# A change to a kernel

A Trainium2 kernel in raw Bass. Each change is traced through the code before it is run; then its result is given, and at the end why.

## The inputs

From the reference program:

~~~python
kernel_name = 'mk_hybrid_d1_jaxref_r8_d2dd53'
~~~

The reference program's inputs, by name, type and shape:

~~~text
L0_attn_a_hidden_states: float32 [8, 256, 256]
L0_attn_a_W_in: float32 [4384, 256]
L0_attn_a_conv_w: float32 [2304, 4]
L0_attn_a_conv_b: float32 [2304]
L0_attn_a_dt_bias: float32 [32]
L0_attn_a_A_log: float32 [32]
L0_attn_a_D_param: float32 [32]
L0_attn_a_norm_w: float32 [2048]
L0_attn_a_W_out: float32 [256, 2048]
L0_attn_b_w_qkv: float32 [256, 768]
L0_attn_b_b_qkv: float32 [768]
L0_attn_b_w_out: float32 [256, 256]
L0_attn_b_b_out: float32 [256]
L0_ffn_gate_w: float32 [256, 32]
L0_ffn_w_gate: float32 [32, 256, 96]
L0_ffn_w_up: float32 [32, 256, 96]
L0_ffn_w_down: float32 [32, 96, 256]
~~~

## The kernel

This version passes the check below. Parts that the changes do not touch are left out, as marked.

~~~python
from contextlib import ExitStack
import concourse.bass as bass
from concourse import mybir
ALU = mybir.AluOpType
ACT = mybir.ActivationFunctionType
AXX = mybir.AxisListType.X
F32 = mybir.dt.float32
BF16 = mybir.dt.bfloat16
F16 = mybir.dt.float16
I32 = mybir.dt.int32
ds = bass.ds
P = 128
B, L, D = 8, 256, 256
T = B * L
NT = T // P
KD = D // P
TB = L // P
NORM_EPS = 1e-5
H, PH, N, TAPS = 32, 64, 128, 4
# ... lines 20 to 24 left out
HG = 8
NHG = H // HG
AH, HD = 16, 16
SCALE = HD ** -0.5
NEG = -1.0e30
E, FI, TOPK = 32, 96, 8
CAP = 2 * (T * TOPK // E)
FT = E * FI // P
GT_TOK = 512
NG = T // GT_TOK
PARTS = 3
X_SCALE = 1024.0
TOP = 2.0 ** 14
PASSES = ((0, 0), (0, 1), (1, 0))
EXPONENT = 0x7F800000
# ... lines 40 to 42 left out
    def sb(self, name, shape, dt=F32):
        return self.stack.enter_context(self.nc.sbuf_tensor(name, shape, dt))
    def sem(self, name):
        self.sems.append(self.stack.enter_context(self.nc.semaphore(name)))
        return self.sems[-1]
# ... lines 48 to 53 left out
def normalise(nc, tag, c, load=None):
    with ExitStack() as inner:
        ph = Core(nc, inner)
        st = ph.sb(tag + "_stats", [P, NT, 6])
# ... lines 58 to 69 left out
        high = ph.sem(tag + "_high")
# ... lines 71 to 128 left out
    nj = len(jobs)
    scale, unscale = c.sb(tag + "_scale", [P, nj]), c.sb(tag + "_unscale", [P, nj])
# ... lines 131 to 133 left out
        mx, most = p.sb(tag + "_max", [P, nj]), p.sb(tag + "_most", [P, nj])
        loaded = [p.sem(f"{tag}_loaded_{name}") for name, _, _ in jobs]
        (max_ready, most_ready, floor_ready, power_ready, inverse_ready, scale_ready, high_ready, low_ready) = (
            p.sem(f"{tag}_{n}") for n in ("max", "most", "floor", "power", "inverse", "scale", "high", "low"))
# ... lines 138 to 174 left out
def split_matmul(pe, out, w, x, start=True):
    for n, (i, j) in enumerate(PASSES):
        for k in range(KD):
            mm = pe.matmul(out, w(i, k), x(j, k), start=(start and n == 0 and k == 0),
                           stop=(n == len(PASSES) - 1 and k == KD - 1))
    return mm
# ... lines 181 to 193 left out
        undo = m.sb("undo_in", [P, 1])
# ... lines 195 to 306 left out
def mixer_loop(nc, c, w_in, w_out, nrm_w, conv_w, conv_b, d_row, dt_tok, loaded_in, loaded_out, cum_parts, ncum_parts, undo, p):
    PAIRS = [(XT, XT + 1)] + [(2 * i, 2 * i + 1) for i in range(XT // 2)]
    NP = len(PAIRS)
# ... lines 310 to 313 left out
    ES = 6
# ... lines 315 to 330 left out
    bank = c.bank
    (w_scaled, consts, pair_ready, tap_done, tap_dve, conv_done, silu_done, gate_ready, gate_done, g_ready, g_done,
     xturn_ready, xturn_done, turn_ready, turn_done, xdt_done, dx_done, e_ready, exp_done, m_dve, m_pool, y_done,
     y_added, gated, squared, out_ready, x_added, ss_ready, ms_ready, rs_ready) = (p.sem("mx_" + n) for n in (
         "w_scaled", "consts", "pair_ready", "tap_done", "tap_dve", "conv_done", "silu_done", "gate_ready",
         "gate_done", "g_ready", "g_done", "xturn_ready", "xturn_done", "turn_ready", "turn_done", "xdt_done",
         "dx_done", "e_ready", "exp_done", "m_dve", "m_pool", "y_done", "y_added", "gated", "squared", "out_ready",
         "x_added", "ss_ready", "ms_ready", "rs_ready"))
    rows = [p.sem("rows0"), p.sem("rows1")]
    START = {"xturn_done": 1, "turn_done": 2, "xdt_done": 2, "dx_done": 2, "e_ready": 12, "exp_done": 2, "y_done": 2,
             "y_added": 1, "gated": 1, "squared": 2, "out_ready": 2, "x_added": 1, "gate_done": 1, "m_pool": 1}
    (XTD, TD, XD, DX, ER, XP, YD, YA, GTD, SQ, OR, XA, GD, MP) = START.values()
# ... lines 343 to 394 left out
            def scores(b, tr):
                g, first = tr // 2, 4 * (tr % 2)
                if tr % 2 == 0:
                    pe.wait_ge(rows[g % 2], 64 * b + 32 * (g // 2 + 1))
                for n in range(3):
                    u = 3 * tr + n
                    pe.wait_ge(exp_done, EU * b + u - 1 + XP)
                    cols = bank[2 + u % 2][:, :].rearrange("p (j l) -> p j l", l=(L if n < 2 else P))[:, :, 0:P]
                    nj = 2 if n < 2 else 4
                    pe.matmul(cols, c.identb[:, :], c.before[:, :].unsqueeze(1).broadcast_to([P, nj, P]),
                              start=True, stop=False, skip_group_check=True)
                    for j in range(nj):
                        h = first + (2 * n + j if n < 2 else j)
                        lo, w = (0, L) if n < 2 else (P, P)
                        mm = pe.matmul(bank[2 + u % 2][:, j * w:(j + 1) * w], lrow[:, g % 2, h, lo:lo + P],
                                       rrow[:, g % 2, h, lo:lo + w], start=False, stop=True, skip_group_check=True)
                    mm.then_inc(e_ready, 1)
# ... lines 412 to 438 left out
            def project(b, t):
                if t == 0:
                    pe.wait_ge(y_added, NHG * (b + 1) + YA)
                pe.wait_ge(turn_done, XU * b + (t + 1) * NHG + TD)
                for ch in range(XT):
                    mm = pe.matmul(bank[4 + t][:, 0:D], gT[:, t, ch, :], w_out[:, ch, :],
                                   start=(ch == 0), stop=(ch == XT - 1))
                mm.then_inc(out_ready, 1)
            def turn(b, more):
                for tr in range(TR):
                    if tr + 1 < TR:
                        scores(b, tr + 1)
                    if more and tr < EARLY:
                        pair(b + 1, tr)
                    outputs(b, tr)
                for q in range(NHG):
                    if more and EARLY + q < NP:
                        pair(b + 1, EARLY + q)
                    g_turn(b, 0, q)
                for q in range(NHG):
                    g_turn(b, 1, q)
                    if more and q % 2:
                        gates(b + 1, q // 2)
                project(b, 0)
                if more:
                    gates(b + 1, 2)
                    gates(b + 1, 3)
                project(b, 1)
                if more:
                    for g in range(4, GU):
                        gates(b + 1, g)
                    b_times_c(b + 1)
                    for v in range(XU):
                        x_turn(b + 1, v)
                    scores(b + 1, 0)
# ... lines 474 to 515 left out
            def exps(b, tr):
                for u in range(3 * tr, 3 * tr + 3):
                    act.wait_ge(e_ready, EU * b + u + 1 + ER)
                    if u % 3 == 0:
                        act.wait_ge(y_done, TR * b + tr - 1 + YD)
                    act.activation(sc[:, u % ES, :], bank[2 + u % 2][:, :], ACT.Exp).then_inc(exp_done, 1)
# ... lines 522 to 604 left out
            def turn(b, more):
                for tr in range(TR):
                    if tr + 1 < TR:
                        decayed(b, tr + 1)
                    if tr % 2 == 0 and tr:
                        gating(b, tr // 2 - 1)
                gating(b, NHG - 1)
                pool.wait_ge(ms_ready, b + 1)
                pool.tensor_tensor(rs[:, :], ms[:, :], expo[:, :], ALU.pow).then_inc(rs_ready, 1)
                if more:
                    for v in range(XU):
                        d_times_x(b + 1, v)
                    decayed(b + 1, 0)
# ... lines 618 to 669 left out
            def turn(b, more):
                for tr in range(TR):
                    if tr + 1 < TR:
                        decayed(b, tr + 1)
                    if tr % 2 == 0 and tr:
                        add_y(b, tr // 2 - 1)
                    if more and tr < EARLY:
                        conv(b + 1, tr)
                add_y(b, NHG - 1)
                if more:
                    for u in range(EARLY, NP):
                        conv(b + 1, u)
                dve.wait_ge(squared, TB * NHG * (b + 1) + SQ)
                dve.reduce_sum(ms[:, :], ssp[:, :, :], axis=AXX).then_inc(ss_ready, 1)
                dve.wait_ge(ss_ready, b + 1)
                dve.tensor_scalar(ms[:, :], ms[:, :], 1.0 / INTER, NORM_EPS, ALU.mult, ALU.add).then_inc(ms_ready, 1)
                dve.wait_ge(rs_ready, b + 1)
                for t in range(TB):
                    dve.wait_ge(out_ready, TB * b + t + 1 + OR)
                    xt = c.x[:, ds(TB * b + t, 1), :].rearrange("p a d -> p (a d)")
                    dve.scalar_tensor_tensor(xt, bank[4 + t][:, 0:D], rs[:, t:t + 1], xt, ALU.mult, ALU.add).then_inc(x_added, 1)
                if more:
                    g_copy(b + 1)
                    for v in range(XU):
                        dt_times_x(b + 1, v)
                    decayed(b + 1, 0)
# ... lines 696 to 705 left out
def route(nc, c, tag, wT, w_router, undo_router, hidden_scale):
    with ExitStack() as inner:
        p = Core(nc, inner)
        sb, sem = (lambda n, *r: p.sb(f"{tag}_{n}", *r)), (lambda n: p.sem(f"{tag}_r_{n}"))
        bank = c.bank
        lgT = sb("lgT", [E, T])
        lg = sb("lg", [P, NT, E])
        top, tot, inv = sb("top", [P, NT]), sb("tot", [P, NT]), sb("inv", [P, NT])
        best, rest, pick = sb("best", [P, NT, TOPK]), sb("rest", [P, NT, E]), sb("pick", [P, NT, E])
        pickb = sb("pickb", [P, NT, E], BF16)
        parts, partsf = sb("parts", [P, NT, PARTS, E], BF16), sb("partsf", [P, NT, PARTS, E])
# ... lines 717 to 722 left out
        with nc.Block() as block:
            @block.tensor
            def _(pe):
# ... lines 726 to 728 left out
                for t in range(NT):
                    if t % 4 == 0:
                        pe.wait_ge(lgT_ready, t // 4 + 1)
                    mm = pe.transpose(bank[4][:, t * E:(t + 1) * E], lgT[:, t * P:(t + 1) * P], c.ident[0:E, 0:E])
# ... lines 733 to 735 left out
                for t in range(NT - 1):
                    mm = pe.matmul(bank[5][:, (t + 1) * E:], c.onesb[:, :],
# ... lines 738 to 741 left out
                for t in range(NT):
                    mm = pe.transpose(bank[t // 4][0:PARTS * E, (t % 4) * P:(t % 4 + 1) * P],
# ... lines 744 to 747 left out
            def _(act):
                for q in range(T // 512):
                    act.wait_ge(lg_ready, q + 1)
                    act.activation(lgT[:, q * 512:(q + 1) * 512], bank[q][0:E, :], ACT.Copy,
                                   scale=undo_router[0:E, 0:1]).then_inc(lgT_ready, 1)
# ... lines 753 to 801 left out
def experts(nc, c, tag, w_gate, w_up, w_down, w_router, k):
    with ExitStack() as inner:
# ... lines 804 to 806 left out
        bank = c.bank
        NS, AHEAD = 4, 2
        act_g = p.sb(tag + "_act", [P, NS, GT_TOK])
        hid = p.sb(tag + "_hid", [P, NS, 2, GT_TOK], F16)
        (gate_ready, up_ready, wide_ready, silu_done, prod_done, full_done, high_done, hid_done, hid_used, x_added) = (
            p.sem(f"{tag}_{n}") for n in ("gate", "up", "wide", "silu", "prod", "full", "high", "hid", "hid_used", "x_added"))
        SD, PD, FD, HD_, HU, XA = 2, 2, 2, NS, NS, 1
        with nc.Block() as block:
            @block.tensor
            def _(pe):
                pe.sem_inc(hid_used, HU)
                def up(g, j):
                    tok = ds(g * GT_TOK, GT_TOK)
# ... lines 820 to 828 left out
                def down(g, j):
# ... lines 830 to 832 left out
                    for t in range(GT_TOK // P):
                        for n, (iw, ih) in enumerate(PASSES):
                            mm = pe.matmul(bank[6 + t // 2][:, (t % 2) * D:(t % 2 + 1) * D],
                                           hid[:, j % NS, ih, t * P:(t + 1) * P], w_down[:, iw, j, :],
                                           start=(j == 0 and n == 0 and t % 2 == 0), stop=(j == FT - 1 and n == 2),
                                           skip_group_check=True)
# ... lines 839 to 853 left out
            def _(act):
# ... lines 855 to 859 left out
                def high(g, j):
# ... lines 861 to 876 left out
            def _(pool):
                pool.sem_inc(hid_done, HD_)
                with pool.Fori(0, NG) as g:
                    for j in range(FT):
                        pool.wait_ge(high_done, FT * g + j + 1)
                        pool.tensor_tensor(hid[:, j % NS, 1, :], act_g[:, j % NS, :], hid[:, j % NS, 0, :], ALU.subtract).then_inc(hid_done, 1)
            @block.vector
            def _(dve):
                dve.sem_inc(prod_done, PD)
                dve.sem_inc(full_done, FD)
                dve.sem_inc(x_added, XA)
# ... lines 888 to 894 left out
                def add(g):
                    dve.wait_ge(hid_used, FT * (g + 1) + HU)
                    for t in range(GT_TOK // P):
                        xt = c.x[:, ds(GT_TOK // P * g + t, 1), :].rearrange("p a d -> p (a d)")
                        ins = dve.scalar_tensor_tensor(xt, bank[6 + t // 2][:, (t % 2) * D:(t % 2 + 1) * D], k["out"], xt,
                                                       ALU.mult, ALU.add)
                    ins.then_inc(x_added, 1)
                for j in range(AHEAD):
                    product(0, j)
                with dve.Fori(0, NG - 1) as g:
                    for j in range(AHEAD, FT):
                        product(g, j)
                    for j in range(AHEAD):
                        product(g + 1, j)
                    add(g)
                for j in range(AHEAD, FT):
                    product(NG - 1, j)
# ... lines 912 to 1092 stand in the diff
    power, folded = m.sb("hidden_power", [P, 1]), m.sb("hidden_folded", [P, 1])
    undo_ready, both_ready, power_ready, inverse_ready, folded_ready, loaded = (
        m.sem("ec_" + n) for n in ("undo", "both", "power", "inverse", "folded", "loaded"))
    with nc.Block() as block:
        @block.sync
        def _(sp):
            sp.dma_start(c.spread[:, :], a["spread"]).then_inc(loaded, 16)
            sp.wait_ge(loaded, 16)
        @block.vector
        def _(dve):
            dve.tensor_scalar(undo[:, :], unscale[:, :], 1.0 / X_SCALE, None, ALU.mult).then_inc(undo_ready, 1)
            dve.tensor_tensor(both[:, :], unscale[:, 1:2], unscale[:, 2:3], ALU.mult).then_inc(both_ready, 1)
            dve.wait_ge(both_ready, 1)
            dve.tensor_scalar(power[:, :], both[:, :], (2 * D * TOP) ** 2 / 2.0 ** 15, None, ALU.mult).then_inc(power_ready, 1)
            dve.wait_ge(power_ready, 1)
            dve.reciprocal(hidden[:, :], power[:, :]).then_inc(inverse_ready, 1)
            dve.tensor_tensor(out[:, :], power[:, :], unscale[:, 3:4], ALU.mult).then_inc(inverse_ready, 1)
            dve.wait_ge(undo_ready, 1)
            dve.wait_ge(inverse_ready, 2)
            dve.tensor_tensor(folded[:, :], hidden[:, :], undo[:, 2:3], ALU.mult).then_inc(folded_ready, 1)
            dve.wait_ge(folded_ready, 1)
    return {"router": undo[:, 0:1], "gate": undo[:, 1:2], "hidden": folded[:, 0:1], "out": out[:, 0:1], "qkv": undo[:, 4:5]}
def build(nc, a, out):
    with ExitStack() as stack:
        c = Core(nc, stack)
        c.bank = [stack.enter_context(nc.psum_tensor(f"bank{i}", [P, 512], F32)) for i in range(8)]
        c.x = c.sb("x", [P, NT, D])
        c.xT = c.sb("xT", [P, 2, KD, T], F16)
        c.ident = c.sb("ident", [P, P])
        c.identb = c.sb("identb", [P, P], BF16)
        c.before = c.sb("before", [P, P], BF16)
        c.after = c.sb("after", [P, P], BF16)
        c.earlier = c.sb("earlier", [P, P], BF16)
        c.onesb = c.sb("onesb", [P, P], BF16)
        loaded = c.sem("x_loaded")
        stored = c.sem("stored")
        xv = a["x"].rearrange("(t p) d -> p t d", p=P)
        with nc.Block() as block:
            @block.sync
            def _(sp):
                sp.dma_start(c.x[:, :, :], xv).then_inc(loaded, 16)
                sp.dma_start(c.ident[:, :], a["ident"]).then_inc(loaded, 16)
                sp.dma_start(c.identb[:, :], a["identb"]).then_inc(loaded, 16)
                sp.dma_start(c.before[:, :], a["before"]).then_inc(loaded, 16)
                sp.dma_start(c.after[:, :], a["after"]).then_inc(loaded, 16)
                sp.dma_start(c.earlier[:, :], a["earlier"]).then_inc(loaded, 16)
                sp.dma_start(c.onesb[:, :], a["onesb"]).then_inc(loaded, 16)
                sp.wait_ge(loaded, 112)
# ... lines 1141 to 1143 left out
        c.spread = m.sb("spread", [PARTS * E, E * FI], BF16)
        w_gate, w_up = (m.sb(n, [P, 2, KD, E * FI], F16) for n in ("w_gate", "w_up"))
        w_down, w_router = m.sb("w_down", [P, 2, FT, D], F16), m.sb("w_router", [P, 2, KD, E], F16)
        wqkv = m.sb("wqkv", [P, 2, KD, 3 * D], F16)
        flat = lambda t: t[:, :, :].rearrange("p k n -> p (k n)")
        flat2 = lambda t: t[:, :, :, :].rearrange("p i k n -> p i (k n)")
        scale, unscale = split_weights(nc, "ew", m, [(n, flat(a["w_" + n]), flat2(t)) for n, t in (
# ... lines 1151 to 1171 stand in the diff
    from concourse import mybir as mb
    from concourse.bass_utils import run_bass_kernel_spmd as run
    import ml_dtypes
# ... lines 1175 to 1182 stand in the diff
        "conv_w": g("L0_attn_a_conv_w").reshape(CT, P, TAPS).transpose(1, 0, 2),
        "conv_b": g("L0_attn_a_conv_b").reshape(CT, P).T,
        "dt_bias": g("L0_attn_a_dt_bias").reshape(H, 1),
        "A_log": g("L0_attn_a_A_log").reshape(H, 1),
        "D": g("L0_attn_a_D_param").reshape(H),
        "norm_w": g("L0_attn_a_norm_w").reshape(XT, P).T,
        "w_out": g("L0_attn_a_W_out").T.reshape(XT, P, D).transpose(1, 0, 2),
        "ident": np.eye(P, dtype=np.float32),
        "identb": np.eye(P).astype(bf),
        "before": (NEG * np.tril(np.ones((P, P)), -1)).astype(bf),
        "after": (NEG * np.triu(np.ones((P, P)), 1)).astype(bf),
# ... lines 1194 to 1200 stand in the diff
        "w_down": g("L0_ffn_w_down").reshape(FT, P, D).transpose(1, 0, 2),
        "w_qkv": w_qkv,
        "bqk": b_qkv[0:2 * D].reshape(4, P).T,
        "bv": b_qkv[2 * D:].reshape(D),
        "wo": g("L0_attn_b_w_out").reshape(KD, P, D).transpose(1, 0, 2),
        "bo": g("L0_attn_b_b_out").reshape(1, D),
# ... lines 1207 to 1214 left out
~~~

## The check

Each version is built for the chip and then run in the instruction-level simulator with its race detector on. The run must end, and the outputs must be finite and agree with the reference within bounds. A version can fail by a data race, a semaphore race, a deadlock, NaN or inf, wrong values, a read of memory that it has not written, or a refusal by the build. The simulator fills memory that was never written with NaN and refuses most reads of bytes that still belong to an earlier tile. The race detector takes semaphore waits and drains, with what follows from them, as order. Queue order serves between TensorE's matmuls and transposes, except in the row-tile case below; on another engine it does not order a compute instruction's write after an earlier compute instruction's read, whatever the distance. It also counts as data races, when nothing orders them, two engines on one PSUM bank and 32-partition quadrant, reads included; two matmuls from different row tiles of one tiling mode into one bank and quadrant; and two Pool instructions in which different Q7 cores both read or both write the same 16 partitions, the cores being counted from each operand's start partition. A wait on an engine's compute instruction covers its earlier compute instructions. Most reads of SBUF or PSUM bytes last written under another tensor's name are refused, padding included.

## Change 1, to the kernel above

~~~diff
--- before.py
+++ after.py
@@ -912,181 +912,352 @@
                 add(NG - 1)
         p.retire()
 def attention(nc, c, w, wqkv, undo):
+    PR, MR = 3 * HD, 3
+    HH = AH // 2
+    NU = 12
+    NQ = 4
+    ES = 6
+    V1 = HD + 1
+    ROW = 2.0 ** 15
+    QTOP = 2.0 ** 12
+    GT = 512
     with ExitStack() as inner:
         p = Core(nc, inner)
         sb, sem = (lambda n, *r: p.sb("at_" + n, *r)), (lambda n: p.sem("at_" + n))
         wo = sb("wo", [P, KD, D])
-        wqk, wv = (wqkv[:, :, :, a:b] for a, b in ((0, 2 * D), (2 * D, 3 * D)))
         bqk, bv, bo = sb("bqk", [P, 4]), sb("bv", [P, D]), sb("bo", [1, D])
-        rmask = sb("rmask", [P, 8])
         ones = sb("ones", [1, P])
-        q_sb, k_sb = sb("q", [P, 2, L]), sb("k", [P, 2, L])
-        kz = sb("kz", [P, 2, 8, L])
-        v_sb = sb("v", [P, TB, D])
-        NU = 12
-        UNITS = [(0, 4 * i, 4) for i in range(4)] + [(1, 2 * i, 2) for i in range(8)]
-        NPS = 3
-        pr = sb("probs", [P, NPS, 512])
-        pT = sb("probsT", [P, NPS, 512])
-        mx, nb = sb("mx", [P, TB, AH]), sb("nb", [P, TB, AH])
-        den, rden = sb("den", [P, TB, AH]), sb("rden", [P, TB, AH])
+        bmax, ball, bound, power, scale, fold, escale = (sb(n, [P, 1]) for n in (
+            "bmax", "ball", "bound", "power", "scale", "fold", "escale"))
+        full = sb("full", [P, 2, GT])
+        parts = sb("parts", [P, 4, 2, GT], F16)
+        q3, k3 = sb("q3", [64, 2, AH, L], F16), sb("k3", [64, 2, AH, L], F16)
+        v_all = sb("v", [P, NT, AH, V1])
+        pT = sb("probsT", [P, ES, 512])
+        mx = sb("mx", [P, 2, HH, TB])
+        neg, negs = sb("neg", [HH * TB, P]), [sb(f"neg_parts{g}", [HH * TB, MR, P], F16) for g in range(2)]
+        unit = sb("unit", [HH * TB, P])
+        rden = sb("rden", [P, TB, AH])
         y, yT = sb("y", [P, TB, D]), sb("yT", [P, KD, L])
         bank = c.bank
-        loaded = sem("loaded")
-        (ones_ready, xb_ready, qk_ready, qk_done, kz_done, v_ready, v_done, s_ready, max_done, nb_done, exp_done,
-         pT_ready, pT_done, y_ready, inv_done, y_done, yT_ready, yT_done, out_ready, x_added) = (sem(n) for n in (
-             "ones", "xb", "qk", "qk_done", "kz", "v_ready", "v_done", "s", "max", "nb", "exp",
-             "pT_ready", "pT_done", "y_ready", "inv", "y_done", "yT_ready", "yT_done", "out", "x_added"))
-        OUT, XA, PTD, PTR, ED, YD, SR, QK, VR, YR = 1, 1, 2, 3, 2, 1, 1, 1, 1, 3
+        qk_parts = nc.dram_tensor("qk_parts", [4, 2 * P, T], F16, kind="Internal").ap()
+        mx_parts = nc.dram_tensor("mx_parts", [B, 2, MR, HH * L], F16, kind="Internal").ap()
+        loaded, const, scales = sem("loaded"), sem("const"), sem("scales")
+        (all_ready, proj_ready, full_ready, high_ready, low_ready, v_ready, v_done, s_ready, max_done, nbt_ready,
+         neg_ready, neg_dve, neg_parts, st_ready, exp_done, pv_ready, inv_done, y_done, yT_ready, yT_done,
+         out_ready, x_added) = (sem(n) for n in (
+             "all", "proj", "full", "high", "low", "v_ready", "v_done", "s", "max", "nbt",
+             "neg", "neg_step", "neg_parts", "st", "exp", "pv", "inv", "y", "yT_ready", "yT_done", "out", "x_added"))
+        saved = [sem(f"saved{n}") for n in range(4)]
+        qk_loaded = [[sem(f"qk_loaded{s}{g}") for g in range(2)] for s in range(2)]
+        mx_saved = [sem(f"mx_saved{g}") for g in range(2)]
+        mx_rows = [sem(f"mx_rows{g}") for g in range(2)]
+        START = {"full": 2, "low": 2, "saved": 16, "v_done": 2, "max": 2, "nbt": 2, "neg": 1, "rows": 16, "exp": 2,
+                 "pv": 2, "y": 1, "x": 1, "neg_parts": 1}
+        FU, LO, SV, VD, MD, NB, NR, RW, XP, PV, YD, XA, NP = START.values()
+        def trio(qd):
+            return [(0, 4 * qd, 4), (1, 4 * qd, 2), (1, 4 * qd + 2, 2)]
         with nc.Block() as block:
             @block.sync
             def _(sp):
-                for dst, src in ((wo, w["wo"]), (bqk, w["bqk"]), (bv, w["bv"].partition_broadcast(P)), (bo, w["bo"]), (rmask, w["rmask"])):
+                for dst, src in ((bqk, w["bqk"]), (wo, w["wo"]), (bv, w["bv"].partition_broadcast(P)), (bo, w["bo"])):
                     sp.dma_start(dst[:], src).then_inc(loaded, 16)
+                with sp.Fori(0, NG) as g:
+                    for n in range(4):
+                        sp.wait_ge(low_ready, 4 * g + n + 1 + LO)
+                        sp.dma_start(qk_parts[n].rearrange("(c p) t -> p c t", p=P)[:, :, ds(g * GT, GT)],
+                                     parts[:, n, :, :]).then_inc(saved[n], 16)
+                sp.wait_ge(const, 4)
+                for n in range(4):
+                    sp.wait_ge(saved[n], 16 * NG + SV)
+                def load(f, slot, g):
+                    if f is not None:
+                        sp.wait_ge(st_ready, NU * (f - 2) + (g + 1) * NU // 2)
+                    tok = ds((slot if f is None else f) * L, L)
+                    hs = slice(g * HH, (g + 1) * HH)
+                    q_rows, k_rows = (qk_parts[2 * i + g].rearrange("(r h) t -> r h t", h=HH)[:, :, tok] for i in range(2))
+                    done = qk_loaded[slot][g]
+                    sp.dma_start(q3[0:2 * HD, slot, hs, :], q_rows[0:2 * HD]).then_inc(done, 16)
+                    sp.dma_start(q3[2 * HD:PR, slot, hs, :], q_rows[0:HD]).then_inc(done, 16)
+                    sp.dma_start(k3[0:HD, slot, hs, :], k_rows[0:HD]).then_inc(done, 16)
+                    sp.dma_start(k3[HD:PR, slot, hs, :], k_rows[0:2 * HD]).then_inc(done, 16)
+                def maxima_rows(f, slot, g):
+                    sp.wait_ge(mx_saved[g], 16 * (f + 1))
+                    sp.dma_start(q3[PR:PR + MR, slot, g * HH:(g + 1) * HH, :],
+                                 mx_parts[ds(f, 1), g].rearrange("f c (h l) -> (f c) h l", l=L)).then_inc(mx_rows[g], 16)
+                for slot in range(2):
+                    for g in range(2):
+                        load(None, slot, g)
+                for g in range(2):
+                    maxima_rows(0, 0, g)
+                with sp.Fori(0, B // 2 - 1) as j:
+                    for i in range(2):
+                        for g in range(2):
+                            load(2 * j + 2 + i, i, g)
+                            maxima_rows(2 * j + 1 + i, (1 + i) % 2, g)
+                for g in range(2):
+                    maxima_rows(B - 1, 1, g)
             @block.gpsimd
             def _(pool):
-                pool.memset(ones[:, :], 1.0).then_inc(ones_ready, 1)
-                pool.wait_ge(loaded, 80)
-                with pool.Fori(0, B) as b:
-                    pool.wait_ge(qk_done, 2 * b + 2)
-                    pool.wait_ge(s_ready, NU * b + SR)
-                    for i in range(2):
-                        pool.tensor_tensor(kz[:, i, :, :], k_sb[:, i:i + 1, :].broadcast_to([P, 8, L]),
-                                           rmask[:, :].unsqueeze(2).broadcast_to([P, 8, L]), ALU.mult).then_inc(kz_done, 1)
+                pool.sem_inc(neg_parts, NP)
+                pool.memset(ones[:, :], 1.0).then_inc(const, 1)
+                pool.memset(unit[:, :], 1.0).then_inc(const, 1)
+                pool.memset(v_all[:, :, :, HD:V1], 1.0).then_inc(const, 1)
+                pool.wait_ge(const, 3)
+                pool.memset(k3[32:64, :, :, :], ROW).then_inc(const, 1)
+                pool.wait_ge(const, 4)
+                pool.wait_ge(scales, 1)
+                pool.partition_all_reduce(ball[:, :], bmax[:, :], P, bass.bass_isa.ReduceOp.max).then_inc(all_ready, 1)
+                def negate(f, g):
+                    pool.wait_ge(mx_rows[g], 16 * f + RW)
+                    pool.wait_ge(neg_ready, 2 * f + g + 1 + NR)
+                    for i in range(MR):
+                        last = i == MR - 1
+                        pool.tensor_tensor(negs[g][:, i, :], neg[:, :], unit[:, :], ALU.mult).then_inc(neg_parts if last else neg_dve, 1)
+                        if not last:
+                            pool.wait_ge(neg_dve, 4 * (2 * f + g) + 2 * i + 1)
+                            pool.tensor_tensor(neg[:, :], neg[:, :], negs[g][:, i, :], ALU.subtract).then_inc(neg_dve, 1)
+                            pool.wait_ge(neg_dve, 4 * (2 * f + g) + 2 * i + 2)
+                        else:
+                            pool.wait_ge(neg_parts, 2 * f + g + 1 + NP)
+                    pool.dma_start(mx_parts[ds(f, 1), g].rearrange("f c (x l) -> (f x) c l", l=P), negs[g][:, :, :]).then_inc(mx_saved[g], 16)
+                pool.sem_inc(mx_rows[0], RW)
+                pool.sem_inc(mx_rows[1], RW)
+                with pool.Fori(0, B) as f:
+                    for g in range(2):
+                        negate(f, g)
             @block.tensor
             def _(pe):
-                pe.sem_inc(v_ready, VR)
-                pe.sem_inc(s_ready, SR)
-                pe.sem_inc(out_ready, OUT)
-                pe.sem_inc(y_ready, YR)
-                pe.wait_ge(loaded, 80)
-                pe.wait_ge(ones_ready, 1)
-                with pe.Fori(0, B) as b:
-                    for i in range(2):
-                        pe.wait_ge(x_added, TB * b + XA)
-                        for j in range(2):
-                            o = (2 * i + j) * P
-                            mm = split_matmul(pe, bank[i][:, j * L:(j + 1) * L], lambda i, k: wqk[:, i, k, o:o + P],
-                                              lambda i, k: c.xT[:, i, k, ds(b * L, L)])
-                        mm.then_inc(qk_ready, 1)
+                pe.sem_inc(nbt_ready, NB)
+                pe.sem_inc(pv_ready, PV)
+                with pe.Fori(0, NG) as g:
+                    for n in range(4):
+                        pe.wait_ge(full_ready, 4 * g + n - 1 + FU)
+                        split_matmul(pe, bank[n % 2][:, :], lambda i, k: wqkv[:, i, k, n * P:(n + 1) * P],
+                                     lambda i, k: c.xT[:, i, k, ds(g * GT, GT)]).then_inc(proj_ready, 1)
+                    for n in range(2):
+                        pe.wait_ge(v_done, 2 * g + n - 1 + VD)
+                        for t in range(2):
+                            mm = split_matmul(pe, bank[2 + n][:, t * D:(t + 1) * D],
+                                              lambda i, k: c.xT[:, i, k, ds(g * GT + (2 * n + t) * P, P)],
+                                              lambda i, k: wqkv[:, i, k, 2 * D:3 * D])
+                        mm.then_inc(v_ready, 1)
+                def scores(f, slot, u):
+                    t, h, n = trio(u // 3)[u % 3]
+                    w_ = (t + 1) * P
+                    if u % (NU // 2) == 0:
+                        pe.wait_ge(qk_loaded[slot][u // (NU // 2)], 64 * (f // 2 + 1) if isinstance(f, int) else 32 * (f - slot) + 64)
+                    pe.wait_ge(max_done, NU * f + u - 1 + MD)
+                    bk = bank[u % 2]
+                    diag = bk[:, :].rearrange("p (j l) -> p j l", l=w_)[:, :, t * P:w_]
+                    pe.matmul(diag, c.identb[:, :], c.after[:, :].unsqueeze(1).broadcast_to([P, n, P]),
+                              start=True, stop=False, skip_group_check=True)
+                    for j in range(n):
+                        mm = pe.matmul(bk[:, j * w_:(j + 1) * w_], q3[0:PR, slot, h + j, t * P:(t + 1) * P],
+                                       k3[0:PR, slot, h + j, 0:w_], start=False, stop=True, skip_group_check=True)
+                    mm.then_inc(s_ready, 1)
+                def maxima_turn(f, g):
+                    pe.wait_ge(max_done, NU * f + (g + 1) * NU // 2 + MD)
+                    pe.wait_ge(neg_ready, 2 * f + g + NR)
+                    pe.transpose(bank[6][0:HH * TB, 0:P], mx[:, g, :, :].rearrange("p h t -> p (h t)"), c.ident[:, :]).then_inc(nbt_ready, 1)
+                def shifted(b, slot, u):
+                    qd, n = divmod(u, 3)
+                    if u % (NU // 2) == 0:
+                        pe.wait_ge(mx_rows[u // (NU // 2)], 16 * (b + 1) + RW)
+                    pe.wait_ge(exp_done, NU * b + u - 1 + XP)
+                    lo, w_, nj = (0, L, 2) if n < 2 else (P, P, 4)
+                    bk = bank[2 + u % 2]
+                    diag = bk[:, :].rearrange("p (j l) -> p j l", l=w_)[:, :, 0:P]
+                    pe.matmul(diag, c.identb[:, :], c.before[:, :].unsqueeze(1).broadcast_to([P, nj, P]),
+                              start=True, stop=False, skip_group_check=True)
+                    for j in range(nj):
+                        h = 4 * qd + (2 * n + j if n < 2 else j)
+                        mm = pe.matmul(bk[:, j * w_:(j + 1) * w_], k3[0:PR + MR, slot, h, lo:lo + P],
+                                       q3[0:PR + MR, slot, h, lo:lo + w_], start=False, stop=True, skip_group_check=True)
+                    mm.then_inc(st_ready, 1)
+                def values(b, qd):
+                    if qd == 0:
+                        pe.wait_ge(y_done, b + YD)
+                    pe.wait_ge(exp_done, NU * b + 3 * (qd + 1) + XP)
+                    for j in range(4):
+                        h = 4 * qd + j
+                        early = pT[:, (3 * qd + j // 2) % ES, (j % 2) * L:(j % 2 + 1) * L]
+                        late = pT[:, (3 * qd + 2) % ES, j * P:(j + 1) * P]
+                        v0, v1 = (v_all[:, ds(TB * b + s, 1), h, :].rearrange("p a d -> p (a d)") for s in range(2))
+                        o = slice(h * V1, (h + 1) * V1)
+                        pe.matmul(bank[4][:, o], early[:, 0:P], v0, start=True, stop=True)
+                        pe.matmul(bank[5][:, o], early[:, P:L], v0, start=True, stop=False)
+                        mm = pe.matmul(bank[5][:, o], late, v1, start=False, stop=True)
+                    mm.then_inc(pv_ready, 1)
+                def y_turn(b):
+                    pe.wait_ge(y_done, b + 1 + YD)
+                    pe.wait_ge(x_added, b + XA)
                     for t in range(TB):
-                        pe.wait_ge(qk_done, 2 * b + t + 1)
-                        split_matmul(pe, bank[t][:, 0:D], lambda i, k: c.xT[:, i, k, ds(b * L + t * P, P)],
-                                     lambda i, k: wv[:, i, k, :]).then_inc(v_ready, 1)
-                    pe.wait_ge(kz_done, 2 * b + 2)
-                    def scores(u):
-                        t, h, n = UNITS[u]
-                        w_ = (t + 1) * P
-                        pe.wait_ge(exp_done, NU * b + u - 1 + ED)
-                        bk = bank[2 + u % 2]
-                        pe.matmul(bk[:, :], q_sb[:, h // 8, t * P:(t + 1) * P], kz[:, h // 8, h % 8:h % 8 + n, 0:w_],
-                                  start=True, stop=True, skip_group_check=True)
-                        diag = bk[:, :].rearrange("p (j l) -> p j l", l=w_)[:, :, t * P:w_]
-                        pe.matmul(diag, c.identb[:, :], c.after[:, :].unsqueeze(1).broadcast_to([P, n, P]),
-                                  start=False, stop=True, skip_group_check=True).then_inc(s_ready, 1)
-                    def turn(u):
-                        pe.wait_ge(exp_done, NU * b + u + 1 + ED)
-                        pe.wait_ge(pT_done, NU * b + u - 1 + PTD)
-                        for j in range(4):
-                            mm = pe.transpose(bank[4 + u % 2][:, j * P:(j + 1) * P], pr[:, u % NPS, j * P:(j + 1) * P], c.ident[:, :])
-                        mm.then_inc(pT_ready, 1)
-                    def values(u):
-                        t, h, n = UNITS[u]
-                        if u == 0:
-                            pe.wait_ge(v_done, TB * (b + 1))
-                        if u in (0, 4):
-                            pe.wait_ge(y_done, TB * b + t + YD)
-                        pe.wait_ge(pT_done, NU * b + u + 1 + PTD)
-                        for j in range(n):
-                            o = bank[6][:, (h + j) * HD:(h + j + 1) * HD]
-                            for s in range(t + 1):
-                                mm = pe.matmul(o, pT[:, u % NPS, (j * (t + 1) + s) * P:(j * (t + 1) + s + 1) * P],
-                                               v_sb[:, s, (h + j) * HD:(h + j + 1) * HD], start=(s == 0), stop=(s == t))
-                        mm.then_inc(y_ready, 1)
-                    scores(0)
-                    scores(1)
-                    for u in range(NU):
-                        turn(u)
-                        if u + 2 < NU:
-                            scores(u + 2)
-                        if u >= 1:
-                            values(u - 1)
-                    values(NU - 1)
-                    for t in range(TB):
-                        pe.wait_ge(y_done, TB * b + t + 1 + YD)
                         for k in range(KD):
                             mm = pe.transpose(bank[7][:, (2 * t + k) * P:(2 * t + k + 1) * P], y[:, t, k * P:(k + 1) * P], c.ident[:, :])
                     mm.then_inc(yT_ready, 1)
+                def project(b):
                     pe.wait_ge(yT_done, b + 1)
                     for t in range(TB):
-                        pe.wait_ge(v_done, TB * (b + 1))
-                        pe.matmul(bank[t][:, 0:D], ones[:, :], bo[:, :], start=True, stop=False)
+                        o = bank[7][:, t * D:(t + 1) * D]
+                        pe.matmul(o, ones[:, :], bo[:, :], start=True, stop=False)
                         for k in range(KD):
-                            mm = pe.matmul(bank[t][:, 0:D], yT[:, k, t * P:(t + 1) * P], wo[:, k, :], start=False, stop=(k == KD - 1))
-                        mm.then_inc(out_ready, 1)
+                            mm = pe.matmul(o, yT[:, k, t * P:(t + 1) * P], wo[:, k, :], start=False, stop=(k == KD - 1))
+                    mm.then_inc(out_ready, 1)
+                def turn(b, slot, first, more):
+                    for qd in range(NQ):
+                        for n in range(3):
+                            shifted(b, slot, 3 * qd + n)
+                            if more:
+                                scores(b + 1, 1 - slot, 3 * qd + n)
+                        if qd:
+                            values(b, qd - 1)
+                        if more and qd == 2:
+                            maxima_turn(b + 1, 0)
+                        if not first and qd == 0:
+                            y_turn(b - 1)
+                        if not first and qd == 1:
+                            project(b - 1)
+                    values(b, NQ - 1)
+                    if more:
+                        maxima_turn(b + 1, 1)
+                pe.wait_ge(loaded, 64)
+                pe.wait_ge(const, 4)
+                for u in range(NU):
+                    scores(0, 0, u)
+                    if u == 8:
+                        maxima_turn(0, 0)
+                maxima_turn(0, 1)
+                pe.wait_ge(v_done, 2 * NG + VD)
+                turn(0, 0, True, True)
+                with pe.Fori(0, B // 2 - 1) as j:
+                    turn(2 * j + 1, 1, False, True)
+                    turn(2 * j + 2, 0, False, True)
+                turn(B - 1, 1, False, False)
+                y_turn(B - 1)
+                project(B - 1)
             @block.scalar
             def _(act):
-                act.sem_inc(exp_done, ED)
-                act.wait_ge(loaded, 80)
-                with act.Fori(0, B) as b:
-                    for i, dst in enumerate((q_sb, k_sb)):
-                        act.wait_ge(qk_ready, 2 * b + i + 1)
-                        for j in range(2):
-                            ins = act.activation(dst[:, j, :], bank[i][:, j * L:(j + 1) * L], ACT.Identity, bias=bqk[:, 2 * i + j:2 * i + j + 1], scale=undo)
-                        ins.then_inc(qk_done, 1)
-                    for u, (t, h, n) in enumerate(UNITS):
-                        w_ = (t + 1) * P
-                        act.wait_ge(nb_done, NU * b + u + 1)
-                        act.wait_ge(pT_ready, NU * b + u - NPS + 1 + PTR)
-                        for j in range(n):
-                            ins = act.activation(pr[:, u % NPS, j * w_:(j + 1) * w_], bank[2 + u % 2][:, j * w_:(j + 1) * w_], ACT.Exp,
-                                                 bias=nb[:, t, h + j:h + j + 1], scale=SCALE, accum_out=den[:, t, h + j:h + j + 1])
-                        ins.then_inc(exp_done, 1)
+                act.sem_inc(neg_ready, NR)
+                act.sem_inc(full_ready, FU)
+                act.sem_inc(exp_done, XP)
+                act.wait_ge(loaded, 64)
+                for n in range(4):
+                    act.sem_inc(saved[n], SV)
+                act.wait_ge(scales, 7)
+                with act.Fori(0, NG) as g:
+                    for n in range(4):
+                        act.wait_ge(proj_ready, 4 * g + n + 1)
+                        act.wait_ge(low_ready, 4 * g + n - 1 + LO)
+                        act.activation(full[:, n % 2, :], bank[n % 2][:, :], ACT.Identity, bias=bqk[:, n:n + 1], scale=fold[:, 0:1])\
+                            .then_inc(full_ready, 1)
+                        act.wait_ge(full_ready, 4 * g + n + 1 + FU)
+                        act.wait_ge(saved[n], 16 * g + SV)
+                        act.activation(parts[:, n, 0, :], full[:, n % 2, :], ACT.Copy).then_inc(high_ready, 1)
+                def exps(b, u):
+                    act.wait_ge(st_ready, NU * b + u + 1)
+                    if u % 3 == 0:
+                        act.wait_ge(pv_ready, NQ * b + u // 3 - 1 + PV)
+                    act.activation(pT[:, u % ES, :], bank[2 + u % 2][:, :], ACT.Exp, scale=escale[:, 0:1]).then_inc(exp_done, 1)
+                def y_copy(b):
                     act.wait_ge(yT_ready, b + 1)
                     act.activation(yT[:, :, :].rearrange("p k (t c) -> p k t c", t=TB),
                                    bank[7][:, :].rearrange("p (t k c) -> p k t c", t=TB, k=KD), ACT.Copy).then_inc(yT_done, 1)
+                def negate(f, g):
+                    act.wait_ge(nbt_ready, 2 * f + g + 1 + NB)
+                    act.wait_ge(neg_parts, 2 * f + g + NP)
+                    act.activation(neg[:, :], bank[6][0:HH * TB, 0:P], ACT.Copy, scale=-1.0 / ROW).then_inc(neg_ready, 1)
+                def turn(b, first, more):
+                    for u in range(NU):
+                        exps(b, u)
+                        if u == 1:
+                            negate(b, 1)
+                        if more and u == 9:
+                            negate(b + 1, 0)
+                        if u == 3 and not first:
+                            y_copy(b - 1)
+                negate(0, 0)
+                turn(0, True, True)
+                with act.Fori(1, B - 1) as b:
+                    turn(b, False, True)
+                turn(B - 1, False, False)
+                y_copy(B - 1)
             @block.vector
             def _(dve):
-                dve.sem_inc(pT_done, PTD)
+                dve.sem_inc(low_ready, LO)
+                dve.sem_inc(v_done, VD)
+                dve.sem_inc(max_done, MD)
                 dve.sem_inc(y_done, YD)
                 dve.sem_inc(x_added, XA)
-                dve.sem_inc(pT_ready, PTR)
-                dve.wait_ge(loaded, 80)
-                with dve.Fori(0, B) as b:
-                    def maxima(u):
-                        t, h, n = UNITS[u]
-                        dve.wait_ge(s_ready, NU * b + u + 1 + SR)
-                        dve.reduce_max(mx[:, t, h:h + n], bank[2 + u % 2][:, :].rearrange("p (j l) -> p j l", j=n), axis=AXX).then_inc(max_done, 1)
-                        dve.wait_ge(max_done, NU * b + u + 1)
-                        dve.tensor_scalar(nb[:, t, h:h + n], mx[:, t, h:h + n], -SCALE, None, ALU.mult).then_inc(nb_done, 1)
-                    def copy(u):
-                        dve.wait_ge(pT_ready, NU * b + u + 1 + PTR)
-                        dve.wait_ge(y_ready, NU * b + u - NPS + 1 + YR)
-                        dve.tensor_copy(pT[:, u % NPS, :], bank[4 + u % 2][:, :]).then_inc(pT_done, 1)
-                    def divide(t):
-                        dve.wait_ge(exp_done, NU * b + (4, NU)[t] + ED)
-                        dve.reciprocal(rden[:, t, :], den[:, t, :]).then_inc(inv_done, 1)
-                        dve.wait_ge(inv_done, TB * b + t + 1)
-                        dve.wait_ge(y_ready, NU * b + (4, NU)[t] + YR)
-                        dve.tensor_tensor(y[:, t, :].rearrange("p (h d) -> p h d", d=HD),
-                                          bank[6][:, 0:D].rearrange("p (h d) -> p h d", d=HD),
-                                          rden[:, t, :].unsqueeze(2).broadcast_to([P, AH, HD]), ALU.mult).then_inc(y_done, 1)
+                dve.wait_ge(loaded, 64)
+                dve.wait_ge(const, 4)
+                dve.reduce_max(bmax[:, :], bqk[:, :], axis=AXX, apply_absolute_value=True).then_inc(scales, 1)
+                dve.wait_ge(all_ready, 1)
+                dve.scalar_tensor_tensor(bound[:, :], undo, 2.0 * D * TOP * X_SCALE, ball[:, :], ALU.mult, ALU.add).then_inc(scales, 1)
+                dve.wait_ge(scales, 2)
+                dve.tensor_scalar(bound[:, :], bound[:, :], 2.0 ** -20, None, ALU.max).then_inc(scales, 1)
+                dve.wait_ge(scales, 3)
+                dve.tensor_scalar(bound[:, :].bitcast(I32), bound[:, :].bitcast(I32), EXPONENT, None, ALU.bitwise_and).then_inc(scales, 1)
+                dve.wait_ge(scales, 4)
+                dve.tensor_scalar(power[:, :], bound[:, :], 1.0 / QTOP, None, ALU.mult).then_inc(scales, 1)
+                dve.wait_ge(scales, 5)
+                dve.reciprocal(scale[:, :], power[:, :]).then_inc(scales, 1)
+                dve.scalar_tensor_tensor(escale[:, :], power[:, :], SCALE, power[:, :], ALU.mult, ALU.mult).then_inc(inv_done, 1)
+                dve.wait_ge(scales, 6)
+                dve.tensor_scalar(bqk[:, :], bqk[:, :], scale[:, 0:1], None, ALU.mult).then_inc(inv_done, 1)
+                dve.wait_ge(inv_done, 2)
+                dve.tensor_tensor(fold[:, :], scale[:, :], undo, ALU.mult).then_inc(scales, 1)
+                with dve.Fori(0, NG) as g:
+                    for n in range(4):
+                        dve.wait_ge(high_ready, 4 * g + n + 1)
+                        dve.tensor_tensor(parts[:, n, 1, :], full[:, n % 2, :], parts[:, n, 0, :], ALU.subtract).then_inc(low_ready, 1)
+                    for n in range(2):
+                        dve.wait_ge(v_ready, 2 * g + n + 1)
+                        for t in range(2):
+                            ins = dve.scalar_tensor_tensor(
+                                v_all[:, ds(4 * g + 2 * n + t, 1), :, 0:HD].rearrange("p a h d -> p (a h) d"),
+                                bank[2 + n][:, t * D:(t + 1) * D].rearrange("p (h d) -> p h d", d=HD), undo,
+                                bv[:, :].rearrange("p (h d) -> p h d", d=HD), ALU.mult, ALU.add)
+                        ins.then_inc(v_done, 1)
+                def maxima(f, u):
+                    t, h, n = trio(u // 3)[u % 3]
+                    g, hh = divmod(h, HH)
+                    if u % (NU // 2) == 0:
+                        dve.wait_ge(nbt_ready, 2 * f + g - 1 + NB)
+                    dve.wait_ge(s_ready, NU * f + u + 1)
+                    dve.reduce_max(mx[:, g, hh:hh + n, t], bank[u % 2][:, :].rearrange("p (j l) -> p j l", j=n), axis=AXX).then_inc(max_done, 1)
+                def divide(b):
+                    dve.wait_ge(pv_ready, NQ * (b + 1) + PV)
                     for t in range(TB):
-                        dve.wait_ge(v_ready, TB * b + t + 1 + VR)
-                        dve.scalar_tensor_tensor(v_sb[:, t, :], bank[t][:, 0:D], undo, bv[:, :], ALU.mult, ALU.add).then_inc(v_done, 1)
-                    maxima(0)
-                    maxima(1)
+                        o = bank[4 + t][:, 0:AH * V1].rearrange("p (h d) -> p h d", d=V1)
+                        ins = dve.reciprocal(rden[:, t, :], o[:, :, HD])
+                    ins.then_inc(inv_done, 1)
+                    dve.wait_ge(inv_done, b + 3)
+                    for t in range(TB):
+                        o = bank[4 + t][:, 0:AH * V1].rearrange("p (h d) -> p h d", d=V1)
+                        ins = dve.tensor_tensor(y[:, t, :].rearrange("p (h d) -> p h d", d=HD), o[:, :, 0:HD],
+                                                rden[:, t, :].unsqueeze(2).broadcast_to([P, AH, HD]), ALU.mult)
+                    ins.then_inc(y_done, 1)
+                def add(b):
+                    dve.wait_ge(out_ready, b + 1)
+                    xt = c.x[:, ds(TB * b, TB), :].rearrange("p a d -> p (a d)")
+                    dve.tensor_tensor(xt, xt, bank[7][:, :], ALU.add).then_inc(x_added, 1)
+                def turn(b, first, more):
                     for u in range(NU):
-                        copy(u)
-                        if u + 2 < NU:
-                            maxima(u + 2)
-                        if u == 4:
-                            divide(0)
-                    divide(1)
-                    dve.wait_ge(out_ready, TB * (b + 1) + OUT)
-                    for t in range(TB):
-                        xt = c.x[:, ds(TB * b + t, 1), :].rearrange("p a d -> p (a d)")
-                        dve.tensor_tensor(xt, xt, bank[t][:, 0:D], ALU.add).then_inc(x_added, 1)
+                        if more:
+                            maxima(b + 1, u)
+                        if u == 8 and not first:
+                            add(b - 1)
+                    if not first:
+                        dve.wait_ge(yT_ready, b)
+                    divide(b)
+                for u in range(NU):
+                    maxima(0, u)
+                turn(0, True, True)
+                with dve.Fori(1, B - 1) as b:
+                    turn(b, False, True)
+                turn(B - 1, False, False)
+                add(B - 1)
         p.retire()
 def expert_constants(nc, c, m, a, scale, unscale):
     undo, hidden, out, both = m.sb("undo_x", [P, 5]), m.sb("hidden_scale", [P, 1]), m.sb("out_scale", [P, 1]), m.sb("gate_up", [P, 1])
@@ -1151,21 +1322,17 @@
             ("router", w_router), ("gate", w_gate), ("up", w_up), ("down", w_down), ("qkv", wqkv))])
         k = expert_constants(nc, c, m, a, scale, unscale)
         ex = (w_gate, w_up, w_down, w_router, k)
-        if STOP >= 2:
-            normalise(nc, "n2", c)
-            experts(nc, c, "e1", *ex)
-        if STOP >= 3:
-            normalise(nc, "n3", c)
-            attention(nc, c, a, wqkv, k["qkv"])
-        if STOP >= 4:
-            normalise(nc, "n4", c)
-            experts(nc, c, "e2", *ex)
+        normalise(nc, "n2", c)
+        experts(nc, c, "e1", *ex)
+        normalise(nc, "n3", c)
+        attention(nc, c, a, wqkv, k["qkv"])
+        normalise(nc, "n4", c)
+        experts(nc, c, "e2", *ex)
         with nc.Block() as block:
             @block.sync
             def _(sp):
                 sp.dma_start(out.rearrange("(t p) d -> p t d", p=P), c.x[:, :, :]).then_inc(stored, 16)
                 sp.wait_ge(stored, 16)
-STOP = 4
 def kernel(**inputs):
     import numpy as np
     import concourse.bacc as bacc
@@ -1175,8 +1342,10 @@
     bf = ml_dtypes.bfloat16
     g = lambda n: np.asarray(inputs[n])
     w_in = g("L0_attn_a_W_in")
-    w_qkv = g("L0_attn_b_w_qkv").reshape(KD, P, 3 * D).transpose(1, 0, 2)
-    b_qkv = g("L0_attn_b_b_qkv")
+    order = np.arange(D).reshape(2, AH // 2, HD).transpose(0, 2, 1).reshape(D)
+    order = np.concatenate([order, D + order, 2 * D + np.arange(D)])
+    w_qkv = g("L0_attn_b_w_qkv")[:, order].reshape(KD, P, 3 * D).transpose(1, 0, 2)
+    b_qkv = g("L0_attn_b_b_qkv")[order]
     arrays = {
         "x": g("L0_attn_a_hidden_states").reshape(T, D),
         "w_in": w_in.T.reshape(KD, P, PROJ).transpose(1, 0, 2),
@@ -1194,7 +1363,6 @@
         "earlier": np.triu(np.ones((P, P)), 1).astype(bf),
         "onesb": np.ones((P, P)).astype(bf),
         "spread": np.tile(np.repeat(np.eye(E), FI, axis=1), (PARTS, 1)).astype(bf),
-        "rmask": np.repeat(np.eye(8, dtype=np.float32), HD, axis=0),
         "w_router": g("L0_ffn_gate_w").reshape(KD, P, E).transpose(1, 0, 2),
         "w_gate": g("L0_ffn_w_gate").transpose(1, 0, 2).reshape(KD, P, E * FI).transpose(1, 0, 2),
         "w_up": g("L0_ffn_w_up").transpose(1, 0, 2).reshape(KD, P, E * FI).transpose(1, 0, 2),
~~~

### Trace

1. Hunks in order.
 - `attention` is rewritten. New or resized SBUF: `full`, `parts`, `q3`, `k3`, `v_all`, `pT` (6 slots), `mx`, `neg`, `negs`, `unit`, and small scale columns. New DRAM: `qk_parts`, `mx_parts`. Banks: 0/1 projection then scores, 2/3 values projection then shifted scores, 4/5 P·V, 6 maxima transpose, 7 y transpose and output.
 - Semaphores are new, with start credits in `START`.
 - `build`: the `STOP` tests go, and all stages always run.
 - `kernel`: the columns of `w_qkv` and `b_qkv` are permuted by `order`, and `rmask` goes.

2. Does the unpacking match? `START` holds 13 values and 13 names receive them, in the same order. SV and RW are 16; FU, LO, VD, MD, NB, XP and PV are 2; NR, YD, XA and NP are 1.

3. Space, in bytes per partition, for the printed persistent tensors: x 16384, xT 16384, masks 1792, spread 6144, gate and up 49152, w_down 24576, router 256, wqkv 6144, small columns about 300. That is about 121130. Attention: wo 2048, bqk/bv/bo/ones 2576, columns about 224, full 4096, parts 8192, q3 and k3 32768, v 17408, pT 12288, mx and rden 256, neg/unit/negs 2560, y and yT 4096. That is about 86512. The total is about 207640, against about 208 KiB, leaving about 5200 bytes. It fits if the left-out lines keep nothing large alive.

4. Layout. `order` makes column g·128 + d·8 + h. `parts[:, n]` is thus q group 0, q group 1, k group 0, k group 1. The store `"(c p) t -> p c t"` puts high and low at rows c·128 + p, and `"(r h) t"` with h=8 gives r = c·16 + d. q3 holds hi, lo, hi; k3 holds hi, hi, lo. The product is hi·hi + lo·hi + hi·lo, as intended.

5. Scale chain. `scales` counts 1 (bmax), 2, 3, 4 (bound), 5 (power), 6 (scale), 7 (fold). `fold` follows `dve.wait_ge(inv_done, 2)`, which covers `escale` and the scaled `bqk`; ScalarE waits for 7. The bound D·2·TOP·unscale plus bias limits |q|/power to 8192, inside F16. Both q and k are divided by power, and `escale` multiplies by power² · SCALE.

6. Projection loop, i = 4g+n. PE waits full_ready i-1+2, so unit i-2 has left its bank. ScalarE waits low_ready i-1+2 before rewriting `full[n % 2]`. `act.wait_ge(saved[n], 16 * g + SV)` holds `parts[n]` until the prior store lands, and VectorE's low half follows through `high_ready`. For V, v_done 2g+n-1+2 protects banks 2 and 3. Each `saved[n]` has one DMA in flight, and its 16 start credits precede the first store through high and low.

7. Can k3's constant rows be overwritten or unwritten? `pool.memset(k3[32:64, :, :, :], ROW)` is bracketed by const 3 and const 4, which also separates Pool's differing core-to-partition mapping. SP waits const 4 before loads that write only rows 0–47. Rows 48–50 keep 32768, legal F16. q3 rows 48–50 come from `maxima_rows`, awaited in `shifted` through mx_rows 16(b+1)+16.

8. q3/k3 reuse. load(2,0,0) waits st_ready 6, load(2,0,1) waits 12; load(7,1,0) waits 12·5+6=66. Frame f-2's scores were issued earlier on PE, so those waits cover both readers. The loader's four DMAs reach 64; the loop's PE wait for frame 2 is 32·2+64=128, for frame 3 32·(3-1)+64=128, right. maxima_rows(3) writes slot 1 after load(3,1,g) already waited on shifted(1).

9. Maxima. `scores` waits max_done 12f+u-1+2, freeing bank u-2. `trio` covers all 512 columns in each unit: 4·128 or 2·256. The diagonal matmul clears the bank; other columns overwrite on first write, as the Trainium skill's PSUM page says of clear bits. VectorE at u=6 of frame 1 waits nbt_ready 2+1-1+2=4, so (0,1) has been transposed before its half of `mx` is rewritten.

10. Negation. ScalarE (f,g) waits nbt 2f+g+3 and neg_parts 2f+g+1. Pool's `neg_dve` waits are 4k+1 to 4k+4 with k=2f+g, four increments a call. `negs[g]` is reused only after mx_rows 16f+16, which follows the DMA of frame f-1. The first wait at f=0 is met only by Pool's own credit, because the rows DMA depends on that same `negate`. All operands are partitions 0–15, one Q7 core. |m|/2^15 fits F16 and three parts restore it closely.

11. DRAM view `"f c (x l) -> (f x) c l"`: x=16 rows h·2+t, agreeing with the transposed `mx`. It merges f of size one with a non-adjacent x; the printed lines do not show how the builder treats this, so it remains a risk, not a finding.

12. Deadlock at the crossing of frames 0 and 1? SP blocks on maxima_rows(0,0,1). ScalarE produces it after exps(0,1); that needs shifted(0,0..1) and mx_rows[0], already issued. Next, maxima_rows(1,1,0) needs act negate(1,0) at u=9 of frame 0, after PE's `maxima_turn(1,0)` at qd=2. maxima_rows(1,1,1) needs exps(1,1), which needs only group 0's rows. PE shifted(1,6) then finds group 1. The ring advances. A middle trip, b=4: load(6,0,0) waits st_ready 54, reached by shifted(4,5), before scores(6) in turn 5. The last frame needs maxima_rows(7,1,g), issued after the loop.

13. exps slots: u and u-6 share one, with pv_ready 4b+qd-1+2 requiring quad qd-2. PE issues values(qd-2) after shifted of qd-1, so no cycle. P·V occupies 16·17=272 columns; bank 5's pair for each head closes before the next head's start. Column 16 of `v_all` is 1.0, giving the denominator.

14. Does VectorE overwrite `rden` and `y` after its own unfinished reads? `dve.wait_ge(yT_ready, b)` follows y_turn(b-1), which waited y_done b+1; the earlier multiply is therefore complete. inv_done b+3 is 2+b+1. yT is rewritten after PE's y_turn(b), later than project(b-1).

15. Bank 7: y_turn waits x_added b+1, `project` waits yT_done b+1, `add` waits out_ready b+1. add(b-1) at u=8 needs project at qd=1, whose y_copy follows exps(b,3); all precede scores unit 8. Banks 4/5 wait y_done b+1 before reuse. Banks 0–3 pass from the projection through `saved` and v_done 10.

16. Masks: `after` hides key above query in [query, key], `before` the same in [key, query]. The masked -1e30 times `escale` gives zero in Exp, and the diagonal survives; with the row's maximum subtracted, each sum is at least about 1.

17. Weighing: no fault was found. The riskiest access is the reload of `q3`/`k3` while PE reads the other frame, closed by `sp.wait_ge(st_ready, NU * (f - 2) + (g + 1) * NU // 2)`. Residual risks are the narrow space and the size-one view merge, both refusals at build. A pass is expected.

Verdict before the run: it passes the check (chance of passing: 77 in 100).

### Result

The version passed the check.

## Why change 1 passed

A near version failed with a data race:

~~~text
RaceCondition: Serialization hazard (Pool instruction with Q7 core 2 writing SBUF partitions 32-47 then Pool instruction with Q7 core 0 writing SBUF partitions 32-47): the earlier instruction is Pool instruction #321 and engine Pool is only synchronized with Pool instructions through #318 when the current instruction issues; two Q7 cores both reading, or both writing, the same 16 SBUF partitions at the same time can corrupt data and hang the Pool engine (seen on trn2 hardware). Make the Pool engine wait for the earlier instruction's completion before it issues the current one.
Earlier instruction:
[cut]
~~~

From that version to this one:

~~~diff
--- before.py
+++ after.py
@@ -1004,4 +1004,5 @@
                 pool.memset(unit[:, :], 1.0).then_inc(const, 1)
                 pool.memset(v_all[:, :, :, HD:V1], 1.0).then_inc(const, 1)
+                pool.wait_ge(const, 3)
                 pool.memset(k3[32:64, :, :, :], ROW).then_inc(const, 1)
                 pool.wait_ge(const, 4)
~~~

The easiest place to break is Pool's opening run of memsets. `pool.memset(v_all[:, :, :, HD:V1], 1.0)` starts at partition 0, so Q7 core 2 writes partitions 32-47. `pool.memset(k3[32:64, :, :, :], ROW)` starts at partition 32, and the cores are counted from there, so core 0 writes the same partitions. The bytes differ, but the hazard goes by partitions.

The line between them, `pool.wait_ge(const, 3)`, keeps it right. Three memsets precede it, each with `.then_inc(const, 1)`, and nothing else has raised `const` by then, so 3 means all three have completed.

The near version lacks only that line. Its message names core 2 then core 0 writing partitions 32-47, with Pool synchronized only through #318 when the earlier instruction is #321. The message as cut does not quote the pair. `v_all` is likely #321, since `ones` covers one partition and `unit` 16, and neither reaches 32.

The rule comes from the message: two Q7 cores must not both write the same 16 partitions at once. The Trainium skill's GPSIMD page adds that consecutive Pool instructions are no barrier between the cores. The later `pool.wait_ge(const, 4)` comes after the `k3` memset and cannot order it.

On a chip. No chip run of this version is shown, and a pass in the simulator leaves that open.

The trace in hindsight. Step 7 decided it: it quoted the `k3` memset, placed it between the `const` waits of 3 and 4, and named Pool's differing core-to-partition mapping, though without the cores or partitions. Step 17 ranked the `q3`/`k3` reload as riskiest; the near run broke at step 7's place instead.

The result settles two open doubts. The sum in step 3, recounted at about 207640 bytes, fits beside the left-out tensors. The view `"f c (x l) -> (f x) c l"` of step 11 is accepted and agrees with the reference. Step 3 rested on left-out lines staying small, and step 11 on unprinted builder behaviour.

To carry over. When Pool instructions follow one another with operands that start at different partitions, work out from each start which Q7 core serves each 16 partitions, and look for a completion wait wherever two cores write the same 16, even if the tensors differ.
